# Raw Bass recommendation tower: pick-row constants carried in the index load, layer 2 split over two PSUM banks and two engines, and a new order of the last groups

A Trainium2 kernel in raw Bass, reviewed for correctness before it was run.

## The reference

~~~python
import numpy as np
import jax
import jax.numpy as jnp
def _softmax(x, axis=-1):
    return jax.nn.softmax(x, axis=axis)
def _gelu(x):
    return jax.nn.gelu(x, approximate=True)
def _silu(x):
    return jax.nn.silu(x)
def _sigmoid(x):
    return jax.nn.sigmoid(x)
def _layernorm(x, axis=-1, eps=1e-05):
    m = jnp.mean(x, axis=axis, keepdims=True)
    v = jnp.var(x, axis=axis, keepdims=True)
    return (x - m) / jnp.sqrt(v + eps)
def _scatter_add(tgt, idx, src, axis=0):
    return tgt.at[idx].add(src)
def _segment_sum(src, seg, n):
    return jax.ops.segment_sum(src, seg, n)
kernel_name = 'mk_dlrm_tower_d1_rec_r8_8ceab6'
def setup_inputs(seed: int=0):
    np.random.seed(seed)
    _w = jnp.asarray
    def _rec_inputs():
        import jax
        import jax.numpy as jnp
        _tk = jax.random.key(seed)
        dense_ctx = jax.random.normal(jax.random.fold_in(_tk, 190), (512, 16), jnp.float32)
        ids = jnp.stack([jax.random.randint(jax.random.fold_in(_tk, 200 + f), (512,), 0, v, jnp.int32) for f, v in enumerate([1250, 1250, 1000, 1000, 125000, 12500, 1000, 1000, 1250, 12500, 1000, 1000, 12500, 1250, 12500, 1000, 12500, 12500, 1000, 1250, 1250, 1000, 12500, 1250, 12500, 1000, 1250])], axis=1)
        tbl_0 = 0.05 * jax.random.normal(jax.random.fold_in(_tk, 500 + 0), (1250, 128), jnp.float32)
        tbl_1 = 0.05 * jax.random.normal(jax.random.fold_in(_tk, 500 + 1), (1250, 128), jnp.float32)
        tbl_2 = 0.05 * jax.random.normal(jax.random.fold_in(_tk, 500 + 2), (1000, 128), jnp.float32)
        tbl_3 = 0.05 * jax.random.normal(jax.random.fold_in(_tk, 500 + 3), (1000, 128), jnp.float32)
        tbl_4 = 0.05 * jax.random.normal(jax.random.fold_in(_tk, 500 + 4), (125000, 128), jnp.float32)
        tbl_5 = 0.05 * jax.random.normal(jax.random.fold_in(_tk, 500 + 5), (12500, 128), jnp.float32)
        tbl_6 = 0.05 * jax.random.normal(jax.random.fold_in(_tk, 500 + 6), (1000, 128), jnp.float32)
        tbl_7 = 0.05 * jax.random.normal(jax.random.fold_in(_tk, 500 + 7), (1000, 128), jnp.float32)
        tbl_8 = 0.05 * jax.random.normal(jax.random.fold_in(_tk, 500 + 8), (1250, 128), jnp.float32)
        tbl_9 = 0.05 * jax.random.normal(jax.random.fold_in(_tk, 500 + 9), (12500, 128), jnp.float32)
        tbl_10 = 0.05 * jax.random.normal(jax.random.fold_in(_tk, 500 + 10), (1000, 128), jnp.float32)
        tbl_11 = 0.05 * jax.random.normal(jax.random.fold_in(_tk, 500 + 11), (1000, 128), jnp.float32)
        tbl_12 = 0.05 * jax.random.normal(jax.random.fold_in(_tk, 500 + 12), (12500, 128), jnp.float32)
        tbl_13 = 0.05 * jax.random.normal(jax.random.fold_in(_tk, 500 + 13), (1250, 128), jnp.float32)
        tbl_14 = 0.05 * jax.random.normal(jax.random.fold_in(_tk, 500 + 14), (12500, 128), jnp.float32)
        tbl_15 = 0.05 * jax.random.normal(jax.random.fold_in(_tk, 500 + 15), (1000, 128), jnp.float32)
        tbl_16 = 0.05 * jax.random.normal(jax.random.fold_in(_tk, 500 + 16), (12500, 128), jnp.float32)
        tbl_17 = 0.05 * jax.random.normal(jax.random.fold_in(_tk, 500 + 17), (12500, 128), jnp.float32)
        tbl_18 = 0.05 * jax.random.normal(jax.random.fold_in(_tk, 500 + 18), (1000, 128), jnp.float32)
        tbl_19 = 0.05 * jax.random.normal(jax.random.fold_in(_tk, 500 + 19), (1250, 128), jnp.float32)
        tbl_20 = 0.05 * jax.random.normal(jax.random.fold_in(_tk, 500 + 20), (1250, 128), jnp.float32)
        tbl_21 = 0.05 * jax.random.normal(jax.random.fold_in(_tk, 500 + 21), (1000, 128), jnp.float32)
        tbl_22 = 0.05 * jax.random.normal(jax.random.fold_in(_tk, 500 + 22), (12500, 128), jnp.float32)
        tbl_23 = 0.05 * jax.random.normal(jax.random.fold_in(_tk, 500 + 23), (1250, 128), jnp.float32)
        tbl_24 = 0.05 * jax.random.normal(jax.random.fold_in(_tk, 500 + 24), (12500, 128), jnp.float32)
        tbl_25 = 0.05 * jax.random.normal(jax.random.fold_in(_tk, 500 + 25), (1000, 128), jnp.float32)
        tbl_26 = 0.05 * jax.random.normal(jax.random.fold_in(_tk, 500 + 26), (1250, 128), jnp.float32)
        _rk = jax.random.fold_in(_tk, 7)
        W_top1 = 0.0521996 * jax.random.normal(jax.random.fold_in(_tk, 801), (367, 512), jnp.float32)
        W_top2 = 0.0441942 * jax.random.normal(jax.random.fold_in(_tk, 802), (512, 256), jnp.float32)
        W_top3 = 0.0625 * jax.random.normal(jax.random.fold_in(_tk, 803), (256, 1), jnp.float32)
        b_top1 = jnp.zeros((512,), jnp.float32)
        b_top2 = jnp.zeros((256,), jnp.float32)
        return (dense_ctx, ids, tbl_0, tbl_1, tbl_2, tbl_3, tbl_4, tbl_5, tbl_6, tbl_7, tbl_8, tbl_9, tbl_10, tbl_11, tbl_12, tbl_13, tbl_14, tbl_15, tbl_16, tbl_17, tbl_18, tbl_19, tbl_20, tbl_21, tbl_22, tbl_23, tbl_24, tbl_25, tbl_26, W_top1, b_top1, W_top2, b_top2, W_top3)
    dense_ctx, ids, tbl_0, tbl_1, tbl_2, tbl_3, tbl_4, tbl_5, tbl_6, tbl_7, tbl_8, tbl_9, tbl_10, tbl_11, tbl_12, tbl_13, tbl_14, tbl_15, tbl_16, tbl_17, tbl_18, tbl_19, tbl_20, tbl_21, tbl_22, tbl_23, tbl_24, tbl_25, tbl_26, W_top1, b_top1, W_top2, b_top2, W_top3 = _rec_inputs()
    def _L0_rec_setup():
        import jax, jax.numpy as jnp
        import numpy as np
        def _tri_indices(num_feas):
            return np.array([i * num_feas + j for j in range(1, num_feas) for i in range(j)], dtype=np.int32)
        key = jax.random.key(seed)
        batch, num_feas, embed_dim = (2048, 27, 128)
        inputs = jax.random.normal(key, (batch, num_feas, embed_dim), dtype=jnp.float32)
        return {'inputs': inputs, 'num_feas': num_feas}
    _L0_rec_all = _L0_rec_setup()
    _L0_rec_in = {k: v for k, v in _L0_rec_all.items() if k in ()}
    del _L0_rec_all
    return {'dense_ctx': dense_ctx, 'ids': ids, 'tbl_0': tbl_0, 'tbl_1': tbl_1, 'tbl_2': tbl_2, 'tbl_3': tbl_3, 'tbl_4': tbl_4, 'tbl_5': tbl_5, 'tbl_6': tbl_6, 'tbl_7': tbl_7, 'tbl_8': tbl_8, 'tbl_9': tbl_9, 'tbl_10': tbl_10, 'tbl_11': tbl_11, 'tbl_12': tbl_12, 'tbl_13': tbl_13, 'tbl_14': tbl_14, 'tbl_15': tbl_15, 'tbl_16': tbl_16, 'tbl_17': tbl_17, 'tbl_18': tbl_18, 'tbl_19': tbl_19, 'tbl_20': tbl_20, 'tbl_21': tbl_21, 'tbl_22': tbl_22, 'tbl_23': tbl_23, 'tbl_24': tbl_24, 'tbl_25': tbl_25, 'tbl_26': tbl_26, 'W_top1': W_top1, 'b_top1': b_top1, 'W_top2': W_top2, 'b_top2': b_top2, 'W_top3': W_top3}
def reference(dense_ctx, ids, tbl_0, tbl_1, tbl_2, tbl_3, tbl_4, tbl_5, tbl_6, tbl_7, tbl_8, tbl_9, tbl_10, tbl_11, tbl_12, tbl_13, tbl_14, tbl_15, tbl_16, tbl_17, tbl_18, tbl_19, tbl_20, tbl_21, tbl_22, tbl_23, tbl_24, tbl_25, tbl_26, W_top1, b_top1, W_top2, b_top2, W_top3):
    import jax
    import jax.numpy as jnp
    def _L0_rec_ref(inputs, num_feas):
        import jax, jax.numpy as jnp
        import numpy as np
        def _tri_indices(num_feas):
            return np.array([i * num_feas + j for j in range(1, num_feas) for i in range(j)], dtype=np.int32)
        dot = jnp.einsum('bnd,bmd->bnm', inputs, inputs)
        idx = jnp.asarray(_tri_indices(num_feas))
        flat = dot.reshape(inputs.shape[0], num_feas * num_feas)
        return flat[:, idx]
    e = jnp.stack([tbl_0[ids[:, 0]], tbl_1[ids[:, 1]], tbl_2[ids[:, 2]], tbl_3[ids[:, 3]], tbl_4[ids[:, 4]], tbl_5[ids[:, 5]], tbl_6[ids[:, 6]], tbl_7[ids[:, 7]], tbl_8[ids[:, 8]], tbl_9[ids[:, 9]], tbl_10[ids[:, 10]], tbl_11[ids[:, 11]], tbl_12[ids[:, 12]], tbl_13[ids[:, 13]], tbl_14[ids[:, 14]], tbl_15[ids[:, 15]], tbl_16[ids[:, 16]], tbl_17[ids[:, 17]], tbl_18[ids[:, 18]], tbl_19[ids[:, 19]], tbl_20[ids[:, 20]], tbl_21[ids[:, 21]], tbl_22[ids[:, 22]], tbl_23[ids[:, 23]], tbl_24[ids[:, 24]], tbl_25[ids[:, 25]], tbl_26[ids[:, 26]]], axis=1)
    z = _L0_rec_ref(e, 27)
    z = z.reshape(z.shape[0], -1)
    h = jnp.concatenate([z, dense_ctx], axis=1)
    h = jnp.maximum(h @ W_top1 + b_top1, 0.0)
    h = jnp.maximum(h @ W_top2 + b_top2, 0.0)
    y = h @ W_top3
    return y
_drawn_inputs = setup_inputs
def setup_inputs(seed=0):
    import zlib
    import numpy as np
    out = dict(_drawn_inputs(seed))
    spreads = {'b_top1': (0.0, 0.1), 'b_top2': (0.0, 0.1)}
    factors = {}
    for name, (base, spread) in spreads.items():
        noise = np.random.default_rng([zlib.crc32(name.encode()), seed]).standard_normal(out[name].shape)
        drawn = base * np.exp(spread * noise) if base else spread * noise
        out[name] = jnp.asarray(drawn.astype(out[name].dtype))
    for name, factor in factors.items():
        out[name] = (out[name] * factor).astype(out[name].dtype)
    return out
~~~

## The kernel before

This version passed the check below.

~~~python
import numpy as np
TABLE_ROWS = [1250, 1250, 1000, 1000, 125000, 12500, 1000, 1000, 1250, 12500, 1000, 1000, 12500, 1250,
              12500, 1000, 12500, 12500, 1000, 1250, 1250, 1000, 12500, 1250, 12500, 1000, 1250]
FEATURES = len(TABLE_ROWS)
BATCH, EMBED, DENSE, HID1, HID2 = 512, 128, 16, 512, 256
PICKED_ROWS = 1000
PICKED = [f for f, rows in enumerate(TABLE_ROWS) if rows == PICKED_ROWS][:7]
FETCHED = [f for f in range(FEATURES) if f not in PICKED]
SLOTS = FETCHED + PICKED
PICKS = len(PICKED)
QUAD = 32
GROUP = 32
GROUPS = BATCH // GROUP
PER_FETCH = 128 // GROUP
FETCHES = len(FETCHED) // PER_FETCH
TILE = 128
TILES = BATCH // TILE
GROUPS_PER_TILE = TILE // GROUP
SET = 4
SETS = GROUP // SET
BLOCK = 9
BLOCKS = FEATURES // BLOCK
PLACES = 2 * BLOCK - 1
QUAD_PLACES = [(0, 5), (5, 8), (8, 13), (13, PLACES)]
STEPS = max(b - a for a, b in QUAD_PLACES)
FREE_QUADS = [c for c, (a, b) in enumerate(QUAD_PLACES) if b - a < STEPS]
DENSE_QUAD, DENSE_STEP = 3, STEPS - 1
WARM_UPS = 11
ORDER = """p0 p1 t0 p2 t1 p3 t2 p4 t3 p5 t4 p6 t5
           d0 d1 t6 d2 d3 t7 d4 a0 t8 d5 b0 t9 d6 c0 d7 t10 d8 a1 t11 d9 b1 t12 d10 c1
           d11 t13 d12 a2 t14 d13 t15 d14 d15 b2 c2 a3 b3 c3""".split()
PICK_K = 125
PICK_CHUNKS = PICKED_ROWS // PICK_K
CHUNKS1, CHUNKS2 = HID1 // 128, HID2 // 128
RAW_RING = 6
TABLE_RING = 3
def build(nc, table, fetch_ids, pick_ids, pick_tables, pick_rows, dense, w1, b1, w2, b2, w3, y):
    import concourse.bass as bass
    from concourse import mybir
    from contextlib import ExitStack
    F32, F32R, I32 = mybir.dt.float32, mybir.dt.float32r, mybir.dt.int32
    ALU, ACT = mybir.AluOpType, mybir.ActivationFunctionType
    ctx = ExitStack()
    with ctx:
        def sb(name, shape, dt=F32):
            return ctx.enter_context(nc.sbuf_tensor(name, shape, dt))
        def pb(name, shape):
            return ctx.enter_context(nc.psum_tensor(name, shape, F32))
        def sem(name):
            return ctx.enter_context(nc.semaphore(name))
        ids_sb = sb("ids_sb", [128, 2, GROUPS * FETCHES], I32)
        rows_sb = sb("rows_sb", [128, GROUPS * FETCHES], I32)
        raw = sb("raw", [128, RAW_RING, FETCHES, EMBED])
        pick_ids_sb = sb("pick_ids_sb", [128, PICKS, BATCH], I32)
        pick_rows_sb = sb("pick_rows_sb", [128, PICK_CHUNKS])
        tab = sb("tab", [128, TABLE_RING, PICK_CHUNKS * EMBED])
        tab_hi = sb("tab_hi", [128, TABLE_RING, PICK_CHUNKS * EMBED], F32R)
        tab_lo = sb("tab_lo", [128, TABLE_RING, PICK_CHUNKS * EMBED], F32R)
        onehot = sb("onehot", [128, PICK_CHUNKS, BATCH], F32R)
        emb = sb("emb", [128, BATCH, QUAD])
        dots = sb("dots", [128, STEPS, BATCH])
        w1_sb = sb("w1_sb", [128, STEPS, HID1])
        w2_sb = sb("w2_sb", [128, CHUNKS1, HID2])
        w3_sb = sb("w3_sb", [128, CHUNKS2])
        b1_sb = sb("b1_sb", [128, CHUNKS1])
        b2_sb = sb("b2_sb", [128, CHUNKS2])
        ident = sb("ident", [128, 128])
        h1 = sb("h1", [128, CHUNKS1, TILE])
        h2 = sb("h2", [128, CHUNKS2, TILE])
        y_sb = sb("y_sb", [1, BATCH])
        turn_ps = pb("turn_ps", [128, 2, 512])
        dots_ps = pb("dots_ps", [128, 4, 512])
        acc_ps = pb("acc_ps", [128, 2, 512])
        ids_in = sem("ids_in")
        rows_ready = sem("rows_ready")
        ident_ready = sem("ident_ready")
        raw_in = [sem(f"raw_in{r}") for r in range(RAW_RING)]
        pick_rows_in = sem("pick_rows_in")
        pick_ids_in = [sem(f"pick_ids_in{n}") for n in range(PICKS)]
        tab_in = [sem(f"tab_in{r}") for r in range(TABLE_RING)]
        hi_ready = sem("hi_ready")
        lo_ready = sem("lo_ready")
        onehot_ready = sem("onehot_ready")
        onehot_used = sem("onehot_used")
        pick_out = sem("pick_out")
        turned_a = sem("turned_a")
        turned_b = sem("turned_b")
        turn_out_a = sem("turn_out_a")
        turn_out_b = sem("turn_out_b")
        pad_zero = sem("pad_zero")
        free_zero = sem("free_zero")
        dense_in = sem("dense_in")
        w1_in = sem("w1_in")
        w23_in = sem("w23_in")
        dotted = sem("dotted")
        dots_out_act = sem("dots_out_act")
        dots_out_dve = sem("dots_out_dve")
        layer1_a = sem("layer1_a")
        layer1_b = sem("layer1_b")
        h1_a = sem("h1_a")
        h1_b = sem("h1_b")
        layer2_done = sem("layer2_done")
        h2_ready = sem("h2_ready")
        layer3_done = sem("layer3_done")
        y_ready = sem("y_ready")
        y_written = sem("y_written")
        FIRST_FETCHES = 3
        DOTS_OUTS = 2 * BLOCKS
        kinds = {"p": "pick", "t": "turn", "d": "dots", "a": "layer1", "b": "layer2", "c": "layer3"}
        order = [(kinds[x[0]], int(x[1:])) for x in ORDER]
        COLS = SET * FEATURES
        def turn_out(engine_copy, g, bank):
            a, b = (0, FIRST_FETCHES) if bank == 0 else (FIRST_FETCHES, FETCHES)
            src = turn_ps[:, bank, 0:(b - a) * 128].rearrange("p (f s) -> p f s", s=GROUP)
            dst = emb[:, g * GROUP:(g + 1) * GROUP, PER_FETCH * a:PER_FETCH * b].rearrange("p s f -> p f s")
            return engine_copy(dst, src)
        def dots_out(engine, engine_copy, g, samples, out):
            half = 2 * (g % 2)
            for turn, block in enumerate(reversed(range(BLOCKS))):
                rows = QUAD if block == BLOCKS - 1 else BLOCK * (block + 1)
                for at, s in enumerate(samples):
                    if turn >= 1:
                        engine.wait_ge(out, DOTS_OUTS * g + 2 * (turn - 1) + at + 1)
                    for c, (k0, k1) in enumerate(QUAD_PLACES):
                        j = FEATURES * s + (BLOCK * block + 1 + k0) % FEATURES
                        src = dots_ps[QUAD * s:QUAD * s + rows, half:half + 2, 0:4 * COLS].rearrange(
                            "p b (q x) -> p b q x", q=4)[:, :, :, j:j + k1 - k0]
                        dst = dots[QUAD * c:QUAD * c + rows, 0:k1 - k0, g * GROUP:(g + 1) * GROUP].rearrange(
                            "p t (b q s) -> p b q t s", b=2, q=4)[:, :, :, :, s]
                        last = engine_copy(dst, src)
                    last.then_inc(out, 1)
        def load_table(queue, n):
            rows = pick_tables[n].rearrange("(p c) d -> p (c d)", c=PICK_CHUNKS)
            queue.dma_start(tab[0:120, n % TABLE_RING, :], rows[0:120, :]).then_inc(tab_in[n % TABLE_RING], 16)
            queue.dma_start(tab[120:PICK_K, n % TABLE_RING, :], rows[120:PICK_K, :]).then_inc(tab_in[n % TABLE_RING], 16)
        block = ctx.enter_context(nc.Block())
        @block.sync
        def _(sp):
            sp.dma_start(ids_sb[:, :, :], fetch_ids.rearrange("i p n -> p i n")).then_inc(ids_in, 16)
            sp.dma_start(pick_rows_sb[:, :], pick_rows).then_inc(pick_rows_in, 16)
            for n in range(PICKS):
                sp.dma_start(pick_ids_sb[:, n, :], pick_ids[n:n + 1, :].broadcast_to([128, BATCH])).then_inc(pick_ids_in[n], 16)
                if n >= TABLE_RING:
                    sp.wait_ge(lo_ready, n - TABLE_RING + 1)
                    sp.wait_ge(hi_ready, n - TABLE_RING + 1)
                if n >= 1:
                    load_table(sp, n)
                if n == 2:
                    sp.dma_start(w1_sb[:, :, :], w1).then_inc(w1_in, 16)
            sp.dma_start(w2_sb[:, :, :], w2.rearrange("(c p) n -> p c n", p=128)).then_inc(w23_in, 16)
            sp.dma_start(w3_sb[:, :], w3).then_inc(w23_in, 16)
            sp.dma_start(b1_sb[:, :], b1).then_inc(w23_in, 16)
            sp.dma_start(b2_sb[:, :], b2).then_inc(w23_in, 16)
            sp.wait_ge(free_zero, len(FREE_QUADS))
            sp.dma_start(dots[DENSE_QUAD * QUAD:DENSE_QUAD * QUAD + DENSE, DENSE_STEP, :], dense).then_inc(dense_in, 16)
            sp.wait_ge(y_ready, TILES)
            sp.dma_start(y, y_sb[:, :]).then_inc(y_written, 16)
            sp.wait_ge(y_written, 16)
        @block.gpsimd
        def _(pool):
            nc.gpsimd.memset(ident[:, :], 0.0).then_inc(ident_ready, 1)
            pool.wait_ge(ident_ready, 1)
            nc.gpsimd.affine_select(out=ident[:, :], in_=ident[:, :], compare_op=ALU.not_equal, fill=1.0, base=0,
                                    pattern=[[-1, 128]], channel_multiplier=1).then_inc(ident_ready, 1)
            pool.wait_ge(ident_ready, 2)
            for i, c in enumerate(FREE_QUADS):
                if i >= 1:
                    pool.wait_ge(free_zero, i)
                k0, k1 = QUAD_PLACES[c]
                nc.gpsimd.memset(dots[QUAD * c:QUAD * (c + 1), k1 - k0:STEPS, :], 0.0).then_inc(free_zero, 1)
            pool.wait_ge(rows_ready, 1)
            for g in range(GROUPS):
                if g >= RAW_RING:
                    pool.wait_ge(turned_b, g - RAW_RING + 1)
                for k in range(FETCHES):
                    at = g * FETCHES + k
                    pool.indirect_dma_start(raw[:, g % RAW_RING, k, :], None, table,
                                            bass.IndirectOffsetOnAxis(rows_sb[:, at:at + 1], 0)).then_inc(
                                                raw_in[g % RAW_RING], 16)
        @block.vector
        def _(dve):
            nc.vector.memset(emb[:, :, FEATURES:QUAD], 0.0).then_inc(pad_zero, 1)
            dve.wait_ge(ids_in, 16)
            nc.vector.tensor_tensor(rows_sb[:, :], ids_sb[:, 0, :], ids_sb[:, 1, :], ALU.add).then_inc(rows_ready, 1)
            dve.wait_ge(pick_rows_in, 16)
            for kind, n in order:
                if kind == "pick":
                    dve.wait_ge(pick_ids_in[n], 16)
                    for c in range(PICK_CHUNKS):
                        if n >= 1:
                            dve.wait_ge(onehot_used, (n - 1) * PICK_CHUNKS + c + 1)
                        nc.vector.tensor_scalar(onehot[0:PICK_K, c, :], pick_ids_sb[0:PICK_K, n, :],
                                                pick_rows_sb[0:PICK_K, c:c + 1], None, ALU.is_equal).then_inc(onehot_ready, 1)
                        if c == (PICK_CHUNKS - 1 if n == 0 else 0):
                            dve.wait_ge(hi_ready, n + 1)
                            dve.wait_ge(tab_in[n % TABLE_RING], 32 * (n // TABLE_RING + 1))
                            if n >= TABLE_RING:
                                dve.wait_ge(onehot_used, PICK_CHUNKS * (n - TABLE_RING + 1))
                            nc.vector.tensor_tensor(tab_lo[0:PICK_K, n % TABLE_RING, :], tab[0:PICK_K, n % TABLE_RING, :],
                                                    tab_hi[0:PICK_K, n % TABLE_RING, :].bitcast(F32), ALU.subtract).then_inc(lo_ready, 1)
                elif kind == "dots":
                    dve.wait_ge(dotted, n + 1)
                    dots_out(dve, nc.vector.tensor_copy, n, (2, 3), dots_out_dve)
                elif kind == "layer1":
                    if n == 0:
                        dve.wait_ge(w23_in, 64)
                    if n >= 1:
                        dve.wait_ge(layer2_done, n)
                    dve.wait_ge(layer1_b, n + 1)
                    for m in (2, 3):
                        last = nc.vector.tensor_scalar(h1[:, m, :], acc_ps[:, 1, 128 * (m - 2):128 * (m - 1)],
                                                       b1_sb[:, m:m + 1], 0.0, ALU.add, ALU.max)
                    last.then_inc(h1_b, 1)
        @block.scalar
        def _(act):
            load_table(act, 0)
            def high_half(n):
                act.wait_ge(tab_in[n % TABLE_RING], 32 * (n // TABLE_RING + 1))
                if n >= TABLE_RING:
                    act.wait_ge(onehot_used, PICK_CHUNKS * (n - TABLE_RING + 1))
                nc.scalar.copy(tab_hi[0:PICK_K, n % TABLE_RING, :], tab[0:PICK_K, n % TABLE_RING, :]).then_inc(hi_ready, 1)
            for kind, n in order:
                if kind == "pick":
                    if n == 0:
                        high_half(0)
                    if n + 1 < PICKS:
                        high_half(n + 1)
                    if n >= 1:
                        act.wait_ge(onehot_used, PICK_CHUNKS * n)
                        nc.scalar.copy(emb[:, :, len(FETCHED) + n - 1], acc_ps[:, (n - 1) % 2, :]).then_inc(pick_out, 1)
                elif kind == "turn":
                    if n == PICKS - 2:
                        act.wait_ge(onehot_used, PICK_CHUNKS * PICKS)
                        nc.scalar.copy(emb[:, :, FEATURES - 1], acc_ps[:, (PICKS - 1) % 2, :]).then_inc(pick_out, 1)
                    act.wait_ge(turned_a, n + 1)
                    turn_out(nc.scalar.copy, n, 0).then_inc(turn_out_a, 1)
                    act.wait_ge(turned_b, n + 1)
                    turn_out(nc.scalar.copy, n, 1).then_inc(turn_out_b, 1)
                elif kind == "dots":
                    act.wait_ge(dotted, n + 1)
                    dots_out(act, nc.scalar.copy, n, (0, 1), dots_out_act)
                elif kind == "layer1":
                    if n == 0:
                        act.wait_ge(w23_in, 64)
                    if n >= 1:
                        act.wait_ge(layer2_done, n)
                    act.wait_ge(layer1_a, n + 1)
                    for m in (0, 1):
                        last = nc.scalar.activation(h1[:, m, :], acc_ps[:, 0, 128 * m:128 * (m + 1)], ACT.Relu,
                                                    bias=b1_sb[:, m:m + 1])
                    last.then_inc(h1_a, 1)
                elif kind == "layer2":
                    if n >= 1:
                        act.wait_ge(layer3_done, n)
                    act.wait_ge(layer2_done, n + 1)
                    for m in range(CHUNKS2):
                        last = nc.scalar.activation(h2[:, m, :], acc_ps[:, 0, 128 * m:128 * (m + 1)], ACT.Relu,
                                                    bias=b2_sb[:, m:m + 1])
                    last.then_inc(h2_ready, 1)
                else:
                    act.wait_ge(layer3_done, n + 1)
                    nc.scalar.copy(y_sb[:, n * TILE:(n + 1) * TILE], acc_ps[0:1, 1, 0:TILE]).then_inc(y_ready, 1)
        @block.tensor
        def _(pe):
            pe.wait_ge(ident_ready, 2)
            for _ in range(WARM_UPS):
                nc.tensor.matmul(turn_ps[:, 1, 0:128], ident[:, :], ident[:, :], start=True, stop=True)
            for kind, n in order:
                if kind == "pick":
                    pe.wait_ge(hi_ready, n + 1)
                    if n >= 1:
                        pe.wait_ge(lo_ready, n + 1)
                    if n >= 2:
                        pe.wait_ge(pick_out, n - 1)
                    passes = [[(tab_hi, c)] for c in range(PICK_CHUNKS)] + [[(tab_lo, c)] for c in range(PICK_CHUNKS)]
                    if n >= 1:
                        passes = [[(tab_hi, c), (tab_lo, c)] for c in range(PICK_CHUNKS)]
                    for products in passes:
                        for part, c in products:
                            if part is tab_hi:
                                pe.wait_ge(onehot_ready, n * PICK_CHUNKS + c + 1)
                            elif n == 0 and c == 0:
                                pe.wait_ge(lo_ready, 1)
                            last = nc.tensor.matmul(acc_ps[:, n % 2, :], part[0:PICK_K, n % TABLE_RING, EMBED * c:EMBED * (c + 1)],
                                                    onehot[0:PICK_K, c, :], start=part is tab_hi and c == 0,
                                                    stop=part is tab_lo and c == PICK_CHUNKS - 1)
                        if part is tab_lo:
                            last.then_inc(onehot_used, 1)
                elif kind == "turn":
                    pe.wait_ge(raw_in[n % RAW_RING], 16 * FETCHES * (n // RAW_RING + 1))
                    if n >= 1:
                        pe.wait_ge(turn_out_a, n)
                    for k in range(FETCHES):
                        if k == FIRST_FETCHES and n >= 1:
                            pe.wait_ge(turn_out_b, n)
                        bank, at = (0, k) if k < FIRST_FETCHES else (1, k - FIRST_FETCHES)
                        last = nc.tensor.transpose(turn_ps[:, bank, 128 * at:128 * (at + 1)], raw[:, n % RAW_RING, k, :], ident[:, :])
                        if k == FIRST_FETCHES - 1:
                            last.then_inc(turned_a, 1)
                    last.then_inc(turned_b, 1)
                elif kind == "dots":
                    if n == 0:
                        pe.wait_ge(pad_zero, 1)
                        pe.wait_ge(pick_out, PICKS)
                    pe.wait_ge(turn_out_a, n + 1)
                    pe.wait_ge(turn_out_b, n + 1)
                    if n >= 2:
                        pe.wait_ge(dots_out_act, DOTS_OUTS * (n - 1))
                        pe.wait_ge(dots_out_dve, DOTS_OUTS * (n - 1))
                    for q in range(SETS):
                        at = n * GROUP + SET * q
                        bank = 2 * (n % 2) + q // 4
                        last = nc.tensor.matmul(dots_ps[:, bank, COLS * (q % 4):COLS * (q % 4 + 1)],
                                                emb[:, at:at + SET, :].rearrange("p s f -> p (s f)"),
                                                emb[:, at:at + SET, 0:FEATURES], start=True, stop=True)
                    last.then_inc(dotted, 1)
                elif kind == "layer1":
                    done = DOTS_OUTS * GROUPS_PER_TILE * (n + 1)
                    pe.wait_ge(dots_out_act, done)
                    pe.wait_ge(dots_out_dve, done)
                    if n == 0:
                        pe.wait_ge(w1_in, 16)
                        pe.wait_ge(dense_in, 16)
                    if n >= 1:
                        pe.wait_ge(h2_ready, n)
                        pe.wait_ge(y_ready, n)
                    for m in range(CHUNKS1):
                        for t in range(STEPS):
                            last = nc.tensor.matmul(acc_ps[:, m // 2, 128 * (m % 2):128 * (m % 2 + 1)],
                                                    w1_sb[:, t, 128 * m:128 * (m + 1)], dots[:, t, n * TILE:(n + 1) * TILE],
                                                    start=t == 0, stop=t == STEPS - 1)
                        if m == 1:
                            last.then_inc(layer1_a, 1)
                    last.then_inc(layer1_b, 1)
                elif kind == "layer2":
                    pe.wait_ge(h1_a, n + 1)
                    pe.wait_ge(h1_b, n + 1)
                    if n == 0:
                        pe.wait_ge(w23_in, 64)
                    for m in range(CHUNKS2):
                        for k in range(CHUNKS1):
                            last = nc.tensor.matmul(acc_ps[:, 0, 128 * m:128 * (m + 1)], w2_sb[:, k, 128 * m:128 * (m + 1)],
                                                    h1[:, k, :], start=k == 0, stop=k == CHUNKS1 - 1)
                    last.then_inc(layer2_done, 1)
                else:
                    pe.wait_ge(h2_ready, n + 1)
                    for k in range(CHUNKS2):
                        last = nc.tensor.matmul(acc_ps[0:1, 1, 0:TILE], w3_sb[:, k:k + 1], h2[:, k, :],
                                                start=k == 0, stop=k == CHUNKS2 - 1)
                    last.then_inc(layer3_done, 1)
def kernel(**inputs):
    import concourse.bacc as bacc
    from concourse import mybir
    from concourse.bass_utils import run_bass_kernel_spmd
    tables = [np.ascontiguousarray(inputs[f"tbl_{f}"]) for f in range(FEATURES)]
    ids = np.ascontiguousarray(inputs["ids"])
    fetch_ids = ids[:, FETCHED].reshape(GROUPS, GROUP, FETCHES, PER_FETCH).transpose(3, 1, 0, 2).reshape(128, -1)
    starts = np.concatenate([[0], np.cumsum([TABLE_ROWS[f] for f in FETCHED])[:-1]]).astype(np.int32)
    base = np.broadcast_to(starts.reshape(1, 1, FETCHES, PER_FETCH), (GROUPS, GROUP, FETCHES, PER_FETCH))
    pick_rows = np.arange(PICK_K * PICK_CHUNKS, dtype=np.float32).reshape(PICK_K, PICK_CHUNKS)
    pick_rows = np.concatenate([pick_rows, np.zeros((128 - PICK_K, PICK_CHUNKS), np.float32)])
    W1 = np.ascontiguousarray(inputs["W_top1"])
    w1 = np.zeros((4, QUAD, STEPS, HID1), W1.dtype)
    for i in range(FEATURES):
        for c, (k0, k1) in enumerate(QUAD_PLACES):
            for k in range(k0, k1):
                j = (i // BLOCK * BLOCK + 1 + k) % FEATURES
                if j // BLOCK != i // BLOCK or j > i:
                    lo, hi = sorted((SLOTS[i], SLOTS[j]))
                    w1[c, i, k - k0] = W1[hi * (hi - 1) // 2 + lo]
    w1[DENSE_QUAD, 0:DENSE, DENSE_STEP] = W1[FEATURES * (FEATURES - 1) // 2:]
    arrays = {
        "table": np.concatenate([tables[f] for f in FETCHED]),
        "fetch_ids": np.stack([fetch_ids, base.transpose(3, 1, 0, 2).reshape(128, -1)]),
        "pick_ids": ids[:, PICKED].T,
        **{f"pick_table{n}": tables[f] for n, f in enumerate(PICKED)},
        "pick_rows": pick_rows,
        "dense": inputs["dense_ctx"].T,
        "w1": w1.reshape(128, STEPS, HID1),
        "b1": inputs["b_top1"].reshape(CHUNKS1, 128).T,
        "w2": inputs["W_top2"],
        "b2": inputs["b_top2"].reshape(CHUNKS2, 128).T,
        "w3": inputs["W_top3"].reshape(CHUNKS2, 128).T,
    }
    arrays = {k: np.ascontiguousarray(a) for k, a in arrays.items()}
    nc = bacc.Bacc("TRN2", target_bir_lowering=False, num_devices=1)
    ap = {k: nc.dram_tensor(f"in_{k}", a.shape, mybir.dt.from_np(a.dtype), kind="ExternalInput").ap() for k, a in arrays.items()}
    y = nc.dram_tensor("out_y", (1, BATCH), mybir.dt.float32, kind="ExternalOutput").ap()
    build(nc, ap["table"], ap["fetch_ids"], ap["pick_ids"], [ap[f"pick_table{n}"] for n in range(PICKS)],
          ap["pick_rows"], ap["dense"], ap["w1"], ap["b1"], ap["w2"], ap["b2"], ap["w3"], y)
    r = run_bass_kernel_spmd(nc, [{f"in_{k}": a for k, a in arrays.items()}], core_ids=[0])
    return r.results[0]["out_y"].reshape(BATCH, 1)
~~~

## The change

The change shortens the start and the tail of the kernel. The pick-row constants travel as eight extra int32 columns of the index load and the Vector engine converts them to fp32, which removes one small DMA and its wait. Layer 2 writes its two halves into separate PSUM banks, so that the Scalar engine and the Vector engine each apply bias and ReLU to one half while TensorE goes on, and layer 3 begins as soon as the first half is ready. In the last tile, `d13`, `d14` and `a2` are moved to keep TensorE fed.

~~~diff
--- before.py
+++ after.py
@@ -27,15 +27,15 @@
 DENSE_QUAD, DENSE_STEP = 3, STEPS - 1
 WARM_UPS = 11
 ORDER = """p0 p1 t0 p2 t1 p3 t2 p4 t3 p5 t4 p6 t5
            d0 d1 t6 d2 d3 t7 d4 a0 t8 d5 b0 t9 d6 c0 d7 t10 d8 a1 t11 d9 b1 t12 d10 c1
-           d11 t13 d12 a2 t14 d13 t15 d14 d15 b2 c2 a3 b3 c3""".split()
+           d11 t13 d12 d13 t14 d14 a2 t15 d15 b2 c2 a3 b3 c3""".split()
 PICK_K = 125
 PICK_CHUNKS = PICKED_ROWS // PICK_K
 CHUNKS1, CHUNKS2 = HID1 // 128, HID2 // 128
 RAW_RING = 6
 TABLE_RING = 3
-def build(nc, table, fetch_ids, pick_ids, pick_tables, pick_rows, dense, w1, b1, w2, b2, w3, y):
+def build(nc, table, fetch_ids, pick_ids, pick_tables, dense, w1, b1, w2, b2, w3, y):
     import concourse.bass as bass
     from concourse import mybir
     from contextlib import ExitStack
     F32, F32R, I32 = mybir.dt.float32, mybir.dt.float32r, mybir.dt.int32
@@ -47,9 +47,9 @@
         def pb(name, shape):
             return ctx.enter_context(nc.psum_tensor(name, shape, F32))
         def sem(name):
             return ctx.enter_context(nc.semaphore(name))
-        ids_sb = sb("ids_sb", [128, 2, GROUPS * FETCHES], I32)
+        ids_sb = sb("ids_sb", [128, 2 * GROUPS * FETCHES + PICK_CHUNKS], I32)
         rows_sb = sb("rows_sb", [128, GROUPS * FETCHES], I32)
         raw = sb("raw", [128, RAW_RING, FETCHES, EMBED])
         pick_ids_sb = sb("pick_ids_sb", [128, PICKS, BATCH], I32)
         pick_rows_sb = sb("pick_rows_sb", [128, PICK_CHUNKS])
@@ -74,9 +74,9 @@
         ids_in = sem("ids_in")
         rows_ready = sem("rows_ready")
         ident_ready = sem("ident_ready")
         raw_in = [sem(f"raw_in{r}") for r in range(RAW_RING)]
-        pick_rows_in = sem("pick_rows_in")
+        pick_rows_ready = sem("pick_rows_ready")
         pick_ids_in = [sem(f"pick_ids_in{n}") for n in range(PICKS)]
         tab_in = [sem(f"tab_in{r}") for r in range(TABLE_RING)]
         hi_ready = sem("hi_ready")
         lo_ready = sem("lo_ready")
@@ -98,10 +98,12 @@
         layer1_a = sem("layer1_a")
         layer1_b = sem("layer1_b")
         h1_a = sem("h1_a")
         h1_b = sem("h1_b")
-        layer2_done = sem("layer2_done")
-        h2_ready = sem("h2_ready")
+        layer2_a = sem("layer2_a")
+        layer2_b = sem("layer2_b")
+        h2_a = sem("h2_a")
+        h2_b = sem("h2_b")
         layer3_done = sem("layer3_done")
         y_ready = sem("y_ready")
         y_written = sem("y_written")
         FIRST_FETCHES = 3
@@ -135,10 +137,9 @@
             queue.dma_start(tab[120:PICK_K, n % TABLE_RING, :], rows[120:PICK_K, :]).then_inc(tab_in[n % TABLE_RING], 16)
         block = ctx.enter_context(nc.Block())
         @block.sync
         def _(sp):
-            sp.dma_start(ids_sb[:, :, :], fetch_ids.rearrange("i p n -> p i n")).then_inc(ids_in, 16)
-            sp.dma_start(pick_rows_sb[:, :], pick_rows).then_inc(pick_rows_in, 16)
+            sp.dma_start(ids_sb[:, :], fetch_ids).then_inc(ids_in, 16)
             for n in range(PICKS):
                 sp.dma_start(pick_ids_sb[:, n, :], pick_ids[n:n + 1, :].broadcast_to([128, BATCH])).then_inc(pick_ids_in[n], 16)
                 if n >= TABLE_RING:
                     sp.wait_ge(lo_ready, n - TABLE_RING + 1)
@@ -180,10 +181,12 @@
         @block.vector
         def _(dve):
             nc.vector.memset(emb[:, :, FEATURES:QUAD], 0.0).then_inc(pad_zero, 1)
             dve.wait_ge(ids_in, 16)
-            nc.vector.tensor_tensor(rows_sb[:, :], ids_sb[:, 0, :], ids_sb[:, 1, :], ALU.add).then_inc(rows_ready, 1)
-            dve.wait_ge(pick_rows_in, 16)
+            fetched = GROUPS * FETCHES
+            nc.vector.tensor_tensor(rows_sb[:, :], ids_sb[:, 0:fetched], ids_sb[:, fetched:2 * fetched], ALU.add).then_inc(rows_ready, 1)
+            nc.vector.tensor_copy(pick_rows_sb[:, :], ids_sb[:, 2 * fetched:2 * fetched + PICK_CHUNKS]).then_inc(pick_rows_ready, 1)
+            dve.wait_ge(pick_rows_ready, 1)
             for kind, n in order:
                 if kind == "pick":
                     dve.wait_ge(pick_ids_in[n], 16)
                     for c in range(PICK_CHUNKS):
@@ -204,14 +207,19 @@
                 elif kind == "layer1":
                     if n == 0:
                         dve.wait_ge(w23_in, 64)
                     if n >= 1:
-                        dve.wait_ge(layer2_done, n)
+                        dve.wait_ge(layer2_b, n)
                     dve.wait_ge(layer1_b, n + 1)
                     for m in (2, 3):
                         last = nc.vector.tensor_scalar(h1[:, m, :], acc_ps[:, 1, 128 * (m - 2):128 * (m - 1)],
                                                        b1_sb[:, m:m + 1], 0.0, ALU.add, ALU.max)
                     last.then_inc(h1_b, 1)
+                elif kind == "layer2":
+                    if n >= 1:
+                        dve.wait_ge(layer3_done, n)
+                    dve.wait_ge(layer2_b, n + 1)
+                    nc.vector.tensor_scalar(h2[:, 1, :], acc_ps[:, 1, 0:TILE], b2_sb[:, 1:2], 0.0, ALU.add, ALU.max).then_inc(h2_b, 1)
         @block.scalar
         def _(act):
             load_table(act, 0)
             def high_half(n):
@@ -242,25 +250,22 @@
                 elif kind == "layer1":
                     if n == 0:
                         act.wait_ge(w23_in, 64)
                     if n >= 1:
-                        act.wait_ge(layer2_done, n)
+                        act.wait_ge(layer2_b, n)
                     act.wait_ge(layer1_a, n + 1)
                     for m in (0, 1):
                         last = nc.scalar.activation(h1[:, m, :], acc_ps[:, 0, 128 * m:128 * (m + 1)], ACT.Relu,
                                                     bias=b1_sb[:, m:m + 1])
                     last.then_inc(h1_a, 1)
                 elif kind == "layer2":
                     if n >= 1:
                         act.wait_ge(layer3_done, n)
-                    act.wait_ge(layer2_done, n + 1)
-                    for m in range(CHUNKS2):
-                        last = nc.scalar.activation(h2[:, m, :], acc_ps[:, 0, 128 * m:128 * (m + 1)], ACT.Relu,
-                                                    bias=b2_sb[:, m:m + 1])
-                    last.then_inc(h2_ready, 1)
+                    act.wait_ge(layer2_a, n + 1)
+                    nc.scalar.activation(h2[:, 0, :], acc_ps[:, 0, 0:TILE], ACT.Relu, bias=b2_sb[:, 0:1]).then_inc(h2_a, 1)
                 else:
                     act.wait_ge(layer3_done, n + 1)
-                    nc.scalar.copy(y_sb[:, n * TILE:(n + 1) * TILE], acc_ps[0:1, 1, 0:TILE]).then_inc(y_ready, 1)
+                    nc.scalar.copy(y_sb[:, n * TILE:(n + 1) * TILE], acc_ps[0:1, 0, 0:TILE]).then_inc(y_ready, 1)
         @block.tensor
         def _(pe):
             pe.wait_ge(ident_ready, 2)
             for _ in range(WARM_UPS):
@@ -321,10 +326,10 @@
                     if n == 0:
                         pe.wait_ge(w1_in, 16)
                         pe.wait_ge(dense_in, 16)
                     if n >= 1:
-                        pe.wait_ge(h2_ready, n)
                         pe.wait_ge(y_ready, n)
+                        pe.wait_ge(h2_b, n)
                     for m in range(CHUNKS1):
                         for t in range(STEPS):
                             last = nc.tensor.matmul(acc_ps[:, m // 2, 128 * (m % 2):128 * (m % 2 + 1)],
                                                     w1_sb[:, t, 128 * m:128 * (m + 1)], dots[:, t, n * TILE:(n + 1) * TILE],
@@ -333,20 +338,21 @@
                             last.then_inc(layer1_a, 1)
                     last.then_inc(layer1_b, 1)
                 elif kind == "layer2":
                     pe.wait_ge(h1_a, n + 1)
-                    pe.wait_ge(h1_b, n + 1)
                     if n == 0:
                         pe.wait_ge(w23_in, 64)
                     for m in range(CHUNKS2):
                         for k in range(CHUNKS1):
-                            last = nc.tensor.matmul(acc_ps[:, 0, 128 * m:128 * (m + 1)], w2_sb[:, k, 128 * m:128 * (m + 1)],
+                            if m == 0 and k == 2:
+                                pe.wait_ge(h1_b, n + 1)
+                            last = nc.tensor.matmul(acc_ps[:, m, 0:TILE], w2_sb[:, k, 128 * m:128 * (m + 1)],
                                                     h1[:, k, :], start=k == 0, stop=k == CHUNKS1 - 1)
-                    last.then_inc(layer2_done, 1)
+                        last.then_inc((layer2_a, layer2_b)[m], 1)
                 else:
-                    pe.wait_ge(h2_ready, n + 1)
                     for k in range(CHUNKS2):
-                        last = nc.tensor.matmul(acc_ps[0:1, 1, 0:TILE], w3_sb[:, k:k + 1], h2[:, k, :],
+                        pe.wait_ge((h2_a, h2_b)[k], n + 1)
+                        last = nc.tensor.matmul(acc_ps[0:1, 0, 0:TILE], w3_sb[:, k:k + 1], h2[:, k, :],
                                                 start=k == 0, stop=k == CHUNKS2 - 1)
                     last.then_inc(layer3_done, 1)
 def kernel(**inputs):
     import concourse.bacc as bacc
@@ -356,10 +362,9 @@
     ids = np.ascontiguousarray(inputs["ids"])
     fetch_ids = ids[:, FETCHED].reshape(GROUPS, GROUP, FETCHES, PER_FETCH).transpose(3, 1, 0, 2).reshape(128, -1)
     starts = np.concatenate([[0], np.cumsum([TABLE_ROWS[f] for f in FETCHED])[:-1]]).astype(np.int32)
     base = np.broadcast_to(starts.reshape(1, 1, FETCHES, PER_FETCH), (GROUPS, GROUP, FETCHES, PER_FETCH))
-    pick_rows = np.arange(PICK_K * PICK_CHUNKS, dtype=np.float32).reshape(PICK_K, PICK_CHUNKS)
-    pick_rows = np.concatenate([pick_rows, np.zeros((128 - PICK_K, PICK_CHUNKS), np.float32)])
+    pick_rows = np.arange(128 * PICK_CHUNKS, dtype=np.int32).reshape(128, PICK_CHUNKS)
     W1 = np.ascontiguousarray(inputs["W_top1"])
     w1 = np.zeros((4, QUAD, STEPS, HID1), W1.dtype)
     for i in range(FEATURES):
         for c, (k0, k1) in enumerate(QUAD_PLACES):
@@ -370,12 +375,11 @@
                     w1[c, i, k - k0] = W1[hi * (hi - 1) // 2 + lo]
     w1[DENSE_QUAD, 0:DENSE, DENSE_STEP] = W1[FEATURES * (FEATURES - 1) // 2:]
     arrays = {
         "table": np.concatenate([tables[f] for f in FETCHED]),
-        "fetch_ids": np.stack([fetch_ids, base.transpose(3, 1, 0, 2).reshape(128, -1)]),
+        "fetch_ids": np.concatenate([fetch_ids, base.transpose(3, 1, 0, 2).reshape(128, -1), pick_rows], axis=1),
         "pick_ids": ids[:, PICKED].T,
         **{f"pick_table{n}": tables[f] for n, f in enumerate(PICKED)},
-        "pick_rows": pick_rows,
         "dense": inputs["dense_ctx"].T,
         "w1": w1.reshape(128, STEPS, HID1),
         "b1": inputs["b_top1"].reshape(CHUNKS1, 128).T,
         "w2": inputs["W_top2"],
@@ -386,7 +390,7 @@
     nc = bacc.Bacc("TRN2", target_bir_lowering=False, num_devices=1)
     ap = {k: nc.dram_tensor(f"in_{k}", a.shape, mybir.dt.from_np(a.dtype), kind="ExternalInput").ap() for k, a in arrays.items()}
     y = nc.dram_tensor("out_y", (1, BATCH), mybir.dt.float32, kind="ExternalOutput").ap()
     build(nc, ap["table"], ap["fetch_ids"], ap["pick_ids"], [ap[f"pick_table{n}"] for n in range(PICKS)],
-          ap["pick_rows"], ap["dense"], ap["w1"], ap["b1"], ap["w2"], ap["b2"], ap["w3"], y)
+          ap["dense"], ap["w1"], ap["b1"], ap["w2"], ap["b2"], ap["w3"], y)
     r = run_bass_kernel_spmd(nc, [{f"in_{k}": a for k, a in arrays.items()}], core_ids=[0])
     return r.results[0]["out_y"].reshape(BATCH, 1)
~~~

## The check

The check is the build for the chip, then a run in the instruction-level simulator with its race detector on. The run must end, and the outputs must be finite and agree with the reference within bounds. The ways it can end:

A. it passes
B. a data race: two accesses to the same memory (SBUF, PSUM or DRAM) that nothing orders, a PSUM bank conflict among them
C. a semaphore race: a wait that different increments can meet, or an increment or clear that is not ordered with a wait and can change what the wait sees
D. deadlock or hang: instructions wait on each other for ever, whether the build finds the cycle, the simulator stops, or the run times out
E. NaN or inf turns up in an output or on the way
F. wrong values: finite, but they differ from the reference by more than the check allows
G. a read of memory that was never written or still holds another tile's data, or an access out of bounds
H. the build refuses the kernel: no space, an operand or instruction that the hardware rules do not allow, or a check of the builder such as low-precision accumulation
I. the chip stops the program with an error

## The review, before the run

**PSUM `acc_ps`, the riskiest part.** Layer 2 now writes `acc_ps[:, m, 0:TILE]`, and layer 3 writes and is read from `acc_ps[0:1, 0, 0:TILE]`.

- Bank 0, layer 1 to layer 2: ACT reads bank 0 and raises `h1_a`. PE waits `pe.wait_ge(h1_a, n + 1)` before the first layer 2 matmul.
- Bank 1, layer 1 to layer 2: DVE reads bank 1 and raises `h1_b`. PE waits for it at `m == 0 and k == 2`, before any `m == 1` matmul. The two earlier matmuls write bank 0 only and read `h1[:, 0]` and `h1[:, 1]`, both covered by `h1_a`.
- Bank 0, layer 2 to layer 3: ACT's read raises `h2_a`. PE waits for `(h2_a, h2_b)[0]` before the `k == 0` matmul. DVE may still be reading bank 1 then, which is another bank.
- Next tile's layer 1: `y_ready >= n` covers ACT's last read of bank 0, and `h2_b >= n` covers DVE's read of bank 1. `h2_a` was already waited for in layer 3.
- While ACT reads bank 0 for layer 2, PE writes bank 1. ACT and DVE never read the same bank in these steps.
- The pick phase uses both banks. `pe.wait_ge(pick_out, PICKS)` at `d0` closes it before `a0`.

No accumulation group is interrupted by another group in its bank. The waits inside the layer 2 and layer 3 groups only pause PE. By the Trainium skill's PSUM page a starting matmul clears written-bits over the bank and quadrants, not data, so finished columns survive.

**SBUF `h1` and `h2`.** Both `h1` writers wait `layer2_b >= n`. That is raised by the last `m == 1` matmul, so every layer 2 read of tile n-1 is done. The two writers of `h2` take disjoint halves and each waits `layer3_done >= n` before overwriting. Layer 3 waits for each half before reading it.

**Counts.** `layer2_a`, `layer2_b`, `h2_a`, `h2_b` and `layer3_done` each rise by one per tile from a single engine, and all waits are n or n+1. No reference to `layer2_done`, `h2_ready` or `pick_rows_in` remains.

**Deadlock.** All three compute engines walk the same `ORDER`, and each entry waits only on earlier entries, on the same entry's pipeline or on work outside `ORDER`, such as the loads.
- `d13` needs 14 turned groups, and `t13` precedes it. It also needs outputs of groups 0 to 11, count 72.
- `d14` needs `t14` and count 78, which `d12` gives. `d15` needs count 84, which `d13` gives.
- `a2` needs count 6·4·3 = 72, plus `y_ready` and `h2_b` at 2, given by `c1` and `b1`.
- `a3` needs 96, given by `d15`.
- Every t, d, a, b and c index still appears once.

**`dots` and `dots_ps`.** `a2` reads columns 256 to 383 while groups 12 to 14 write columns 384 and up. `d12` and `d13` use different halves of `dots_ps`, and the two-group reuse wait is unchanged.

**Index load.** GROUPS·FETCHES is 80, so `ids_sb` is 168 columns wide. The host concatenates 80 + 80 + 8 int32 columns over 128 rows, and the shapes agree. The slices 0:80, 80:160 and 160:168 match. Row p holds 8p + c, equal to the old constants on partitions 0 to 124, and integers up to 1023 convert to fp32 exactly.

**`pick_rows_sb`.** The conversion raises `pick_rows_ready`, and DVE waits for it before using the result as a pointer scalar. That wait is needed: the Trainium skill's VectorE page says a same-engine read after write is not safe by program order.

**Bias.** DVE now reads `b2_sb[:, 1:2]`. It waited `w23_in >= 64` at `a0`, and all four loads are counted there.

**Space.** SBUF comes to about 176 KiB per partition, and PSUM uses 2 + 4 + 2 = 8 banks.

**Numerics.** Add then max with 0 on DVE equals the Relu with bias it replaces.

The least trusted place is layer 1's reuse of bank 1 after DVE's layer 2 read; `pe.wait_ge(h2_b, n)` closes it.

Chances: A 93%, B 2%, C 1%, D 1%, E 0.5%, F 1%, G 0.5%, H 0.8%, I 0.2%.

Forecast: A

## The result

The version passed the check.

## Why

The version passed: the run ended, the outputs agreed with the reference, and the race detector found nothing. The lines below explain that. No run with a part left out is shown, so every slip described is reasoned from the code and not run.

**Layer 3's bank.** Layer 3 now starts on one half of `h2`: `pe.wait_ge((h2_a, h2_b)[k], n + 1)` waits only for `h2_a` before the `k == 0` matmul. The Vector engine may still be reading `acc_ps[:, 1, 0:TILE]` at that moment. The layer 3 output moved to `acc_ps[0:1, 0, 0:TILE]`, whose bank the Scalar engine has finished reading when `h2_a` rises. Left in bank 1, the first matmul would have written a bank that nothing keeps the Vector engine out of.

**Layer 2's two banks.** Each half has its own bank, `acc_ps[:, m, 0:TILE]`, and its own signal, `last.then_inc((layer2_a, layer2_b)[m], 1)`. The Scalar engine can read bank 0 while TensorE writes bank 1. With both halves still in bank 0, the early `layer2_a` would have let the Scalar engine read a bank under TensorE's second half.

**The delayed wait.** `pe.wait_ge(h1_b, n + 1)` now stands at `m == 0 and k == 2`. The two matmuls before it read `h1[:, 0, :]` and `h1[:, 1, :]`, which `h1_a` covers, and write bank 0. It also precedes every `m == 1` matmul, so bank 1 is not written while the Vector engine still reads layer 1 from it. Moved to `m == 1`, it would have left the reads of `h1[:, 2, :]` and `h1[:, 3, :]` unordered.

**Next tile.** Tile n's layer 1 waits `y_ready` and `h2_b` at n. The `h2_b` wait repeats an order that already holds: TensorE waited for that value before the `k == 1` matmul of the previous layer 3, and `y_ready` follows that layer 3.

**The new order.** `DOTS_OUTS` is 6.
- `d13` follows `t13` and needs count 72, from groups 0 to 11.
- `d14` follows `t14` and needs 78, which `d12` completes.
- `d15` follows `t15` and needs 84, which `d13` completes.
- `a2` needs 72, so it may stand after `d14`. It reads `dots` columns 256 to 383, while groups 12 to 14 write from 384 on.

Had `d13` been put before `t13`, TensorE would have waited for a 14th `turn_out_a` that only a later entry could produce.

**The index load.** The host joins 80 + 80 + 8 columns, and the slices 0:80, 80:160 and 160:168 take them apart. `dtype=np.int32` on `pick_rows` keeps the joined array int32; a wider integer would have promoted the whole array, and the declared input would no longer match `ids_sb`. Row p holds 8p + c, which agrees with `"(p c) d -> p (c d)"`. Partitions 125 to 127 now hold 1000 to 1023 instead of zeros, but the comparison reads only `0:PICK_K`.

**The converted constants.** `dve.wait_ge(pick_rows_ready, 1)` separates the `tensor_copy` from its use as a scalar operand on the same engine. Without it a later instruction could use constants that had not yet landed.

The pass does not show which of these waits are strictly needed, since several orders are held by more than one chain. It also does not show whether the new order is faster.

## On a chip

By the Trainium skill's page "PSUM — Partial Sum Buffer", two engines on one bank and quadrant at once raise an error on the chip; the code's waits and bank choice exclude that in layers 2 and 3, but no chip run is shown. The time gained by the new order and the chip's own rounding in the float32r products are likewise not shown.

## The review in hindsight

The forecast was right. The deciding step followed `acc_ps` bank by bank from layer 1 to the next tile, and noted "DVE may still be reading bank 1 then, which is another bank". The move of layer 3 to bank 0 is what makes that hold. The counts 72, 78, 84 and 96 closed the new order with numbers.

Two points were looser. The review called layer 1's reuse of bank 1 the least trusted place and said `pe.wait_ge(h2_b, n)` closes it. TensorE had already waited for the same `h2_b` value before the `k == 1` matmul of the previous layer 3, so that line is a second lock. The place with less slack is the `k == 0` matmul of layer 3, where only the bank number keeps TensorE away from the Vector engine.

The review also called the joined columns int32 without saying what makes them so. `dtype=np.int32` on `pick_rows` is what keeps the array int32.

## What to carry to other kernels

When one wait is split so that a consumer may start on the first half, list what the producer of the second half may still be reading, and check that the consumer's output shares no PSUM bank with it. When entries of a shared order are moved, recompute each semaphore threshold and confirm that an earlier entry, an earlier step of the same entry, or work outside the order, such as a DMA, that waits on no later entry reaches it. When a DMA is replaced by a conversion on the engine that uses the result, look for a semaphore between the two, because program order on the Vector engine does not make that read safe.
